# A change to a kernel

A Trainium2 kernel in raw Bass. Each change is traced through the code before it is run; then its result is given, and at the end why.

## The inputs

From the reference program:

~~~python
kernel_name = 'mk_audio_tower_d1_tok_audfeat512_r4_236433'
~~~

The reference program's inputs, by name, type and shape:

~~~text
x: float32 [16, 64, 750]
L0_tok_w1: float32 [202, 808]
L0_tok_b1: float32 [808]
L0_tok_w2: float32 [808, 128]
L0_tok_b2: float32 [128]
L0_attn_W_qkv: float32 [128, 1536]
L0_attn_W_out: float32 [512, 128]
L0_attn_b_out: float32 [128]
L0_ffn_Wr: float32 [128, 8]
L0_ffn_W1: float32 [8, 128, 512]
L0_ffn_b1: float32 [8, 512]
L0_ffn_W2: float32 [8, 512, 128]
L0_ffn_b2: float32 [8, 128]
~~~

## The kernel

This version passes the check below. Parts that the changes do not touch are left out, as marked.

~~~python
import math
from contextlib import ExitStack
import numpy as np
import concourse.bass as bass
from concourse import mybir
ds = bass.ds
class Tally:
    def __init__(self, sem):
        self.sem, self.base, self.k = sem, 0, 0
    def up(self, n=1):
        self.k += n
        return self.base + self.k
    def now(self):
        return self.base + self.k
    def enter(self, i, start, per):
        self.start, self.per, self.outer = start, per, self.base + self.k
        self.base, self.k = self.outer + (i - start) * per, 0
    def leave(self, trips):
        assert self.k == self.per, (self.k, self.per)
        self.base, self.k = self.outer + trips * self.per, 0
class Counts:
    def __init__(self, sems):
        self.t = {n: Tally(s) for n, s in sems.items()}
    def up(self, name, n=1):
        return self.t[name].up(n)
    def job(self, s):
        return s, self.t[f"slot{s}"].up()
    def enter(self, i, start, per):
        self.loop = per
        for n, k in per.items():
            self.t[n].enter(i, start, k)
    def leave(self, trips):
        for n in self.loop:
            self.t[n].leave(trips)
PLAN = [("score", 4), ("turn", 0), ("out", 1), ("turn", 1), ("relu", 2), ("score", 5), ("mix", 0),
        ("mix", 1), ("col1", 0), ("turn", 2), ("qk", 0), ("qk", 1), ("relu", 3), ("qk", 2), ("qk", 3),
        ("turn", 3), ("score", 6), ("score", 7), ("mix", 2), ("next", 0), ("next", 1), ("v", 0), ("mix", 3),
        ("next", 2), ("relu", 4), ("next", 3), ("v", 1), ("relu", 5), ("hid", 0), ("turn", 4), ("hid", 1),
# ... lines 39 to 45 stand in the diff
START = [("columns", 3), ("half phases", 1), ("col1", 0), ("real imaginary", 3), ("qk", 0),
# ... lines 47 to 53 stand in the diff
STEPS_BEFORE = tuple((s, d) for s in ("largest", "thresholds", "settle") for d in (0, 1))
STEPS_AFTER = (("residual", 1), "second norm")
# ... lines 56 to 60 left out
def walk(c, plan, skip=()):
    at = 0
    for kind, n in plan:
        job = None
        if kind not in NO_JOB:
            if kind not in skip and (kind, n) not in skip:
                job = c.job(at % 3)
# ... lines 68 to 73 stand in the diff
    n = {f"slot{s}": 0 for s in range(4)}
    at = 0
    for kind, k in PLAN:
        if kind not in NO_JOB:
# ... lines 78 to 82 left out
def audio_tower(nc, x, tok_w1, tok_b1, tok_w2, tok_b2, w_qkv, w_out, b_out, w_r, e_w1, e_b1, e_w2, e_b2,
# ... lines 84 to 87 left out
    P = 128
    B, CH, T = x.shape
    PATCH = 200
    S = -(-T // PATCH)
# ... lines 92 to 94 left out
    D = tok_w2.shape[1]
    MT = HID // P
# ... lines 97 to 99 left out
    ROWS = B * CH
    PARTS = ROWS * S // 1024
    NTOK = ROWS * S
    NT = NTOK // P
    G = NTOK // 512
    SEQ = NTOK // B
    HEADS = 8
# ... lines 107 to 112 stand in the diff
    TINY = 1e-36
# ... lines 114 to 120 stand in the diff
            return ctx.enter_context(nc.sbuf_tensor(name, shape, dt))
        def carve(name, words):
# ... lines 123 to 125 left out
                def cut(shape, dt=f32):
                    n = math.prod(shape[1:]) * (1 if dt != bf16 else 0.5)
                    lo = at[0]
                    at[0] += int(n)
                    assert at[0] <= words, (name, at[0])
                    v = area[0:shape[0], lo:at[0]]
                    if dt != f32:
                        v = v.bitcast(dt)
                    if len(shape) == 2:
                        return v
                    if len(shape) == 3:
                        return v.rearrange("p (a b) -> p a b", b=shape[2])
                    return v.rearrange("p (a b c) -> p a b c", b=shape[2], c=shape[3])
# ... lines 139 to 141 left out
        back = carve("back", 3 * NTOK)
        cut = front()
# ... lines 144 to 152 left out
        cut = front(16384)
# ... lines 154 to 158 left out
        cut = back()
# ... lines 160 to 169 left out
        wr = sb("wr", [P, E])
# ... lines 171 to 173 left out
        hid = sb("hid", [P, MT, 512])
# ... lines 175 to 183 left out
        cut = front()
# ... lines 185 to 190 left out
        o_t = cut([P, 4, SEQ])
        cut = back()
# ... lines 193 to 199 stand in the diff
        top = [sb(f"top{i}", [P, 8, 16]) for i in range(2)]
        csum = sb("csum", [P, 8, 16])
# ... lines 202 to 216 left out
        ident = sb("ident", [P, P])
# ... lines 218 to 222 left out
        BITS = 30
# ... lines 224 to 226 left out
        cut = front()
        pr = cut([P, E, NT])
        seg32 = cut([P, E, NT])
        sel = cut([P, E, NT], bf16)
        gt = cut([P, E, NT], bf16)
        eq = cut([P, E, NT], bf16)
# ... lines 233 to 238 left out
        rest = cut([P, E, NT])
        iota_r = sb("iota_r", [P, P])
        iota_p = sb("iota_p", [P, 1])
        met = [cut([P, E, NT], bf16) for k in range(3)]
# ... lines 243 to 255 left out
        slot_f = sb("slot_f", [P, CT])
        slot_w = cut([P, E, CT])
# ... lines 258 to 264 stand in the diff
        eb2 = [cut([P, D]) for i in range(2)]
        gather_at = [cut([P, CT], i32) for i in range(2)]
# ... lines 267 to 273 stand in the diff
                 "full0", "full1", "full2", "full3",
                 "free0", "free1", "free2", "free3",
                 "held", "pool_held",
                 "x_in", "zero_ok", "basis_in", "w1_in", "tok_w_in", "att_w_in", "const", "fold", "fold_used",
                 "re_ok", "im_ok", "sq_ok", "msq_ok",
                 "mag_ok", "ratio_ok", "atan_ok", "feat_ok", "ve_ok", "rstd_ok", "xn_ok",
                 "xn2_ok", "relu_ok", "tau_ok", "more_ok", "eights_ok", "csum_ok", "cand_ok", "thr_ok", "anymore_ok", "rows_out",
# ... lines 281 to 287 stand in the diff
        block = ctx.enter_context(nc.Block())
        def layernorm(v, c, tiles, to, between):
# ... lines 290 to 296 left out
            v.tensor_scalar(var_eps[:, :], mv[:, :, 1], EPS, None, ALU.add).then_inc(sems["ve_ok"], 1)
            between()
            v.wait_ge(sems["rstd_ok"], c.up("rstd_ok"))
# ... lines 300 to 304 left out
        def _(sp):
            c = Counts(sems)
            for n in ("free0", "free1", "free2", "free3", "fold_used", "rows_out"):
                sp.sem_inc(sems[n], 1)
            xr = x.rearrange("b c t -> (b c) t")
            def part_in(i):
                sp.wait_ge(sems["fold_used"], i + 1)
# ... lines 312 to 314 left out
            for w, lo in ((w1m, 0), (w1a, BINS)):
                for r0, r1 in ((0, 96), (96, BINS)):
                    sp.dma_start(w[r0:r1, :], tok_w1[lo + r0:lo + r1, :]).then_inc(sems["w1_in"], 16)
            part_in(1)
            sp.dma_start(b1c[:, 0:MT], tok_b1[0:MT * P].rearrange("(m p) -> p m", p=P),
                         allow_slow_non_contiguous=True).then_inc(sems["w1_in"], 16)
            sp.dma_start(w2t[:, 0:MT, :], tok_w2[0:MT * P, :].rearrange("(m p) d -> p m d", p=P))\
                .then_inc(sems["tok_w_in"], 16)
            for r0, r1 in HALVES:
                sp.dma_start(w2t[r0:r1, MT, :], tok_w2[MT * P:HID, :]).then_inc(sems["tok_w_in"], 16)
                sp.dma_start(b1c[r0:r1, MT:MT + 1], tok_b1[MT * P:HID].rearrange("(p a) -> p a", a=1))\
                    .then_inc(sems["w1_in"], 16)
            sp.wait_ge(sems["hid_zero"], 1)
            for i in range(2):
                sp.dma_start(plane[0][i * (NTOK // 2):(i + 1) * (NTOK // 2), :].rearrange("(p j) d -> p j d", p=P),
                             hid[:, 0:4, :].rearrange("p m (j d) -> p (m j) d", d=D)).then_inc(sems["plane0_in"], 16)
# ... lines 331 to 334 left out
            sp.dma_start(bob[:, :], b_out.partition_broadcast(P)).then_inc(sems["tok_w_in"], 16)
            part_in(3)
            sp.dma_start(wqkv[:, :], w_qkv).then_inc(sems["att_w_in"], 16)
# ... lines 338 to 351 stand in the diff
                sp.wait_ge(sems["ew_used"], e + 1)
                sp.dma_start(ew1[p][:, :], e_w1[e, :, :]).then_inc(sems[f"ew_in{p}"], 16)
                sp.dma_start(ew2[p][:, :, :], e_w2[e, :, :].rearrange("(k f) d -> f k d", f=P))\
                    .then_inc(sems[f"ew_in{p}"], 16)
                sp.dma_start(eb1[p][:, :], e_b1[e, :].rearrange("(k f) -> f k", f=P),
                             allow_slow_non_contiguous=True).then_inc(sems[f"ew_in{p}"], 16)
                sp.dma_start(eb2[p][:, :], e_b2[e, :].partition_broadcast(P)).then_inc(sems[f"ew_in{p}"], 16)
            def scattered(e):
# ... lines 360 to 372 stand in the diff
            for q in range(4):
                rows = slice(q * NT // 4, (q + 1) * NT // 4)
                sp.wait_ge(sems["z_used"], q + 2)
                sp.dma_start(orow[:, rows, :], h[:, rows, :]).then_inc(sems["out_ok"], 16)
            sp.wait_ge(sems["out_ok"], 64)
        @block.gpsimd
        def _(g):
            c = Counts(sems)
            g.memset(hid[:, 0:4, :], 0.0).then_inc(sems["hid_zero"], 1)
# ... lines 382 to 397 left out
            g.engine_nop().then_inc(sems["const"], 1)
            def power():
                g.wait_ge(sems["ve_ok"], c.up("ve_ok"))
                g.tensor_tensor(rstd[:, :], var_eps[:, :], minus_half[:, :], ALU.pow)\
                    .then_inc(sems["rstd_ok"], 1)
            def anymore(d):
                g.wait_ge(sems["more_ok"], c.up("more_ok"))
                g.sem_inc(sems["pool_held"], 1)
# ... lines 406 to 418 left out
            with g.Fori(0, G // 2 - 2) as r:
# ... lines 420 to 422 left out
                c.leave(G // 2 - 2)
            attention_round()
# ... lines 425 to 430 stand in the diff
            g.partition_all_reduce(all_sum[:, :], ex_sum[:, :], P, RADD).then_inc(sems["sm_ok"], 1)
            g.wait_ge(sems["ex_ok"], 1)
            g.tensor_copy(vals[:, :, :, 0], iota_r[:, 0:NT].unsqueeze(1).to_broadcast([P, E, NT]))
            g.tensor_copy(vals[:, :, :, 1], iota_p[:, :].unsqueeze(1).to_broadcast([P, E, NT]))
            g.wait_ge(sems["round_ok"], 1)
            g.tensor_tensor(rest[:, :, :], pr[:, :, :], vals[:, :, :, 2], ALU.subtract).then_inc(sems["rest_ok"], 1)
# ... lines 437 to 439 left out
            g.engine_nop().then_inc(sems["vals_ok"], 1)
            g.wait_ge(sems["rows_out"], 16 * G + 1)
            def gather(e, p, half=range(CT)):
                g.wait_ge(sems["slots_ok"], e + 1)
                g.wait_ge(sems["xg_used"], e + 1)
                g.sem_inc(sems["pool_held"], 1)
                for s in half:
                    g.indirect_dma_start(xg[p][:, s, :], None, rows2[:, :],
                                         bass.IndirectOffsetOnAxis(ap=gather_at[p][:, s:s + 1], axis=0))\
                        .then_inc(sems[f"xg_in{p}"], 16)
            def scatter(e):
                p = e % 2
                g.wait_ge(sems["y_ok"], e * 2 + 1)
                g.sem_inc(sems["pool_held"], 1)
                for s in range(CT):
                    if s == CT // 2:
# ... lines 456 to 463 stand in the diff
                                        plane[e - 1].rearrange("(p j) d -> p (j d)", p=P), accum_op=ALU.add,
                                        max_dma_last_dim=8192).then_inc(sems["acc"], 16)
                        g.wait_ge(sems["y_ok"], e * 2 + 2)
                        g.sem_inc(sems["pool_held"], 1)
                    g.indirect_dma_start(plane[e][:, :], bass.IndirectOffsetOnAxis(ap=add_at[p][:, s:s + 1], axis=0),
                                         y[p][:, s, :], None).then_inc(sems[f"y_out{p}"], 16)
# ... lines 470 to 482 stand in the diff
        def _(a):
            c = Counts(sems)
            a.dma_start(cosb[:, :], cos_c).then_inc(sems["basis_in"], 16)
            a.dma_start(sinb[:, :], sin_c).then_inc(sems["basis_in"], 16)
            def filled(job):
                a.wait_ge(sems[f"full{job[0]}"], job[1])
            def empty(job, dst, cols, func=ACT.Copy, **kw):
# ... lines 490 to 495 stand in the diff
                    for t in range(2):
                        last = a.activation(
                            dst[:, t * 512:(t + 1) * 512].rearrange("k (r s) -> k s r", s=S),
                            ps[s][0:k, t * 512:(t + 1) * 512].rearrange("k (s r) -> k s r", s=S), ACT.Copy)
                    last.then_inc(sems[f"free{s}"], 1)
            def real_imaginary(i):
# ... lines 502 to 509 left out
                a.activation(re_sq[:, :], ps[2][0:BINS, :], ACT.Square).then_inc(sems["free2"], 1)
                a.activation(im_sq[:, :], ps[3][0:BINS, :], ACT.Square).then_inc(sems["free3"], 1)
                a.drain().then_inc(sems["sq_ok"], 1)
            def magnitudes(i):
# ... lines 514 to 531 left out
            a.wait_ge(sems["plane0_in"], 32)
            def attention_round(t, p, plan=PLAN, skip=()):
                for kind, n, job in walk(c, plan, skip):
                    if kind in ("first", "hid"):
# ... lines 536 to 543 left out
                        last.then_inc(sems[f"free{job[0]}"], 1)
                    elif kind == "emb":
                        filled(job)
                        a.activation(emb[:, :].rearrange("p (b n) -> p b n", b=2),
                                     ps[job[0]][:, :].rearrange("p (b n) -> p b n", b=2)[:, :, 0:2 * D], ACT.Copy)\
                            .then_inc(sems[f"free{job[0]}"], 1)
                    elif kind == "out":
                        empty(job, att[n][:, :], 2 * D)
                    elif kind == "logit":
                        filled(job)
                        a.activation(lg[:, :, ds((t - 1) * 4, 4)].rearrange("p e j -> p j e"),
                                     ps[job[0]][:, 0:4 * E].rearrange("p (j e) -> p j e", e=E), ACT.Copy)\
                            .then_inc(sems[f"free{job[0]}"], 1)
                    elif kind == "columns":
                        columns(n)
                    elif kind == "real imaginary":
                        real_imaginary(n)
                    elif kind == "magnitudes":
# ... lines 562 to 571 stand in the diff
                    elif kind == "v":
                        empty(job, v_sb[1 - p][:, 2 * n:2 * n + 2, :].rearrange("p a n -> p (a n)"), 1024)
                    elif kind in ("score", "next"):
                        empty(job, sc[n][:, :, :].rearrange("p a n -> p (a n)"), 1024)
                    elif kind in ("relu", "relu next"):
                        a.wait_ge(sems["tau_ok"], (t + 1 if kind == "relu next" else t) * 4 + (n // 2 + 1))
                        for r in range(4):
                            a.activation(prob[n % 2][:, r, :], sc[n][:, r, :], ACT.Relu,
                                         bias=minus_tau[:, n // 2, n % 2 * 4 + r:n % 2 * 4 + r + 1])
# ... lines 581 to 593 left out
            attention_round(G - 3, 1)
            attention_round(G - 2, 0, skip=("hid", "emb"))
            attention_round(G - 1, 1, skip=BEFORE)
# ... lines 597 to 608 stand in the diff
            def expert_gelus(n, p):
# ... lines 610 to 627 stand in the diff
            mm = nc.tensor.matmul
            def slot(job):
                c.hidden.pop(job[0], None)
                t_.wait_ge(sems[f"free{job[0]}"], job[1])
                return ps[job[0]]
            def emptied(job):
                t_.wait_ge(sems[f"free{job[0]}"], job[1] + 1)
# ... lines 635 to 640 stand in the diff
                jobs = [c.job(s) for s in range(4)]
                for s, (src, k) in enumerate(((even, BINS), (odd, HALF - 1))):
                    t_.wait_ge(sems["fold"], c.up("fold"))
# ... lines 644 to 647 left out
                t_.wait_ge(sems["basis_in"], 32)
                for s, basis, cols in ((2, cosb, even_t), (3, sinb, odd_t)):
                    emptied(jobs[s - 2])
                    o = slot(jobs[s])
                    for q in range(2):
# ... lines 653 to 658 stand in the diff
                    if kind in ("first", "hid"):
                        g = t + 1 if kind == "first" else t + 2
                        if n == 0:
                            t_.wait_ge(sems["feat_ok"], g + 1)
# ... lines 663 to 674 left out
                    elif kind == "emb":
                        if plan is FIRST:
                            t_.wait_ge(sems["tok_w_in"], 16 * 6)
# ... lines 678 to 692 left out
                    elif kind in ("col1", "col2"):
                        src, ok, g = (xn, "xn_ok", t + 2) if kind == "col1" else (xn2, "xn2_ok", t)
                        t_.wait_ge(sems[ok], g)
# ... lines 696 to 699 left out
                        if kind == "col1":
                            columns = job
                        else:
                            columns2 = job
                    elif kind == "qk":
                        if n == 0:
                            emptied(columns)
                        if n == 0 and plan is START:
                            t_.wait_ge(sems["att_w_in"], 48)
# ... lines 709 to 736 left out
                    elif kind == "turn":
                        t_.wait_ge(sems["relu_ok"], t * 8 + (n + 1))
# ... lines 739 to 763 left out
                    elif kind == "out":
                        emptied(heads[n])
                        o = slot(job)
                        for it in range(2):
                            for k in range(4):
# ... lines 769 to 779 stand in the diff
                spectrum()
            t_.wait_ge(sems["w1_in"], 16 * 7)
# ... lines 782 to 792 left out
            def total(n, masks):
                job = c.job(0)
                o = slot(job)
                for k, mask in enumerate(masks):
                    t_.wait_ge(sems["cnt_in"], n + (k + 1))
                    rows = o[:, k * E * JB:(k + 1) * E * JB].rearrange("p (r j) -> p r j", j=JB)
# ... lines 799 to 810 stand in the diff
                if m is eq:
                    rows = o[:, E * NT:E * (NT + JB)].rearrange("p (r j) -> p r j", j=JB)
                    for j in range(0, NT, JB):
                        mm(rows, ones[:, :], gt[:, :, j:j + JB], start=(j == 0), stop=(j + JB == NT))
# ... lines 815 to 820 stand in the diff
                job = c.job(3)
                o = slot(job)
                for j in range(NT):
                    if quarters is not None and j % (NT // 4) == 0:
                        t_.wait_ge(sems["hot_quarter"], quarters + j // (NT // 4) + 1)
                    last = mm(o[:, 0:5 * CT], lo_hot[:, j, :], hi_val[:, j, :, :].rearrange("p v s -> p (v s)"),
                              start=(j == 0), stop=(j == NT - 1))
                done(job, last)
            def expert_columns(n, p):
                t_.wait_ge(sems[f"xg_in{p}"], (n + 1) * (16 * CT))
                job = c.job(2)
                o = slot(job)
# ... lines 833 to 840 stand in the diff
                jobs = []
                for m in range(F // P):
                    jobs.append(c.job(m % 2))
                    o = slot(jobs[-1])
                    for q in range(CAP // 512):
                        last = mm(o[:, q * 512:(q + 1) * 512], ew1[p][:, m * P:(m + 1) * P],
                                  xg_t[:, q * 512:(q + 1) * 512], start=True, stop=True)
                    done(jobs[-1], last)
                    if m == 1 and ahead is not None:
                        expert_slots(ahead)
                return jobs
            def expert_out(p, hidden):
                for job in hidden:
                    emptied(job)
                job = c.job(3)
                o = slot(job)
                for s in range(CT):
                    for k in range(F // P):
                        last = mm(o[:, s * D:(s + 1) * D], eh[:, k, s * P:(s + 1) * P], ew2[p][:, k, :],
                                  start=(k == 0), stop=(k == F // P - 1))
                    if s + 1 == CT // 2:
# ... lines 862 to 889 stand in the diff
            c = Counts(sems)
            def filled(job):
                v.wait_ge(sems[f"full{job[0]}"], job[1])
                return ps[job[0]]
            def emptied(job):
                v.wait_ge(sems[f"free{job[0]}"], job[1] + 1)
            def free(job, ins):
                ins.then_inc(sems[f"free{job[0]}"], 1)
            v.sem_inc(sems["ew_used"], 2)
# ... lines 899 to 916 left out
            def features(groups):
                for t in groups:
                    v.wait_ge(sems["atan_ok"], t + 1)
                    fa = f_ang[:, t * 512:(t + 1) * 512]
                    v.scalar_tensor_tensor(fa, fa, 2.0, f_cor[t // 2][:, t % 2 * 512:(t % 2 + 1) * 512],
                                           ALU.mult, ALU.add).then_inc(sems["feat_ok"], 1)
# ... lines 923 to 935 left out
            def ratios(i):
                part = slice(i * 1024, (i + 1) * 1024)
# ... lines 938 to 946 left out
                v.tensor_tensor(f_ang[:, part], m[:, :], den[:, :], ALU.mult).then_inc(sems["ratio_ok"], 1)
            def largest(d, jobs, heads=(0, 1)):
                for u in heads:
                    emptied(jobs[u])
                v.sem_inc(sems["held"], 1)
# ... lines 952 to 975 left out
            def laced_thresholds(d, after, job):
# ... lines 977 to 984 left out
                v.sem_inc(sems["held"], 1)
                v.max(top[after % 2][:, 0, 0:8], sc[2 * after][:, 0, :])
                v.wait_ge(sems["eights_ok"], c.up("eights_ok"))
# ... lines 988 to 992 left out
                v.wait_ge(sems["csum_ok"], c.up("csum_ok"))
# ... lines 994 to 996 left out
                v.wait_ge(sems["cand_ok"], c.up("cand_ok"))
                v.tensor_reduce(tau[:, d, :], cand[:, :, :], AX.X, ALU.max).then_inc(sems["thr_ok"], 1)
                v.max(top[after % 2][:, 3, 0:8], sc[2 * after][:, 3, :])
                v.wait_ge(sems["thr_ok"], c.up("thr_ok"))
# ... lines 1001 to 1053 left out
                v.sem_inc(sems["held"], 1)
# ... lines 1055 to 1102 left out
                v.sem_inc(sems["held"], 1)
# ... lines 1104 to 1107 left out
                v.wait_ge(sems["rows_out"], t * 16 + 1)
                v.sem_inc(sems["held"], 1)
                layernorm(v, c, h[:, ds(t * 4, 4), :], xn2, between).then_inc(sems["xn2_ok"], 1)
# ... lines 1111 to 1169 left out
            v.tensor_scalar(var_eps[:, :], mv[:, :, 1], EPS, None, ALU.add).then_inc(sems["ve_ok"], 1)
            v.wait_ge(sems["rows_out"], (G - 1) * 16 + 1)
            v.sem_inc(sems["held"], 1)
            v.wait_ge(sems["rstd_ok"], c.up("rstd_ok"))
# ... lines 1174 to 1176 left out
            last.then_inc(sems["xn2_ok"], 1)
# ... lines 1178 to 1191 left out
            v.tensor_tensor(lg[:, :, :], lg[:, :, :], over_tokens(all_max), ALU.subtract).then_inc(sems["ex_in"], 1)
            v.wait_ge(sems["ex_ok"], 1)
            v.tensor_reduce(ex_sum[:, :], pr[:, :, :], AX.X, ALU.add).then_inc(sems["sm_in"], 1)
# ... lines 1195 to 1197 left out
            v.tensor_tensor(pr[:, :, :], pr[:, :, :], over_tokens(all_sum), ALU.mult).then_inc(sems["pr_ok"], 1)
# ... lines 1199 to 1231 left out
            def ranks(mask):
                v.drain().then_inc(sems["rk_in"], 1)
                filled(c.job(0))
                if mask is eq:
                    v.tensor_reduce(above_thr[:, :], ps[0][:, E * NT:E * (NT + JB)].rearrange("p (r j) -> p r j", j=JB),
                                    AX.X, ALU.add)
                v.tensor_tensor_scan(flat(rank), flat(seg32), ps[0][:, 512:512 + E * NT], 0.0, ALU.mult, ALU.add)
                v.drain()
                if mask is eq:
                    v.tensor_scalar(wanted[:, :], above_thr[:, :], -1.0, float(CAP), ALU.mult, ALU.add)
                v.tensor_tensor(flat(rank), flat(rank), ps[0][:, 0:E * NT], ALU.add).then_inc(sems["free0"], 1)
                v.drain()
# ... lines 1244 to 1259 left out
            v.sem_inc(sems["held"], 1)
# ... lines 1261 to 1263 left out
            def one_hots(e, first=False, quarters=False):
# ... lines 1265 to 1284 left out
            def slots(n, p, first=False):
                e = n * 2 + p
                job = c.job(3)
                free(job, v.tensor_copy(parts[:, :, :].rearrange("p v s -> p (v s)"), filled(job)[:, 0:5 * CT]))
                v.drain()
                if not first:
                    v.wait_ge(sems[f"xg_in{p}"], n * (16 * CT))
                v.scalar_tensor_tensor(gather_at[p][:, :], parts[:, 0, :], float(P), parts[:, 1, :], ALU.mult, ALU.add)
                v.drain().then_inc(sems["slots_ok"], 1)
                v.tensor_tensor(parts[:, 2, :], parts[:, 2, :], parts[:, 3, :], ALU.add)
                v.scalar_tensor_tensor(slot_i[:, ds(e, 1), :].rearrange("p e s -> p (e s)"), parts[:, 1, :], float(NT),
                                       parts[:, 0, :], ALU.mult, ALU.add)
                v.drain()
                v.tensor_tensor(slot_w[:, ds(e, 1), :].rearrange("p e s -> p (e s)"), parts[:, 2, :], parts[:, 4, :],
                                ALU.add)
                v.drain()
            def weighted(n, p):
                e = n * 2 + p
                v.wait_ge(sems[f"ew_in{p}"], (n + 1) * 64)
                v.wait_ge(sems["y_free"], e + 1)
# ... lines 1305 to 1308 left out
                for half in range(2):
                    if half == 0:
                        v.wait_ge(sems["out_half"], e + 1)
                        v.sem_inc(sems["held"], 1)
                    else:
                        filled(job)
                        v.sem_inc(sems["held"], 1)
# ... lines 1316 to 1319 left out
                    weigh = v.tensor_tensor(y[p][:, s0:s1, :], o3,
                                            w[:, s0:s1].unsqueeze(2).to_broadcast([P, CT // 2, D]), ALU.mult)
                    if half == 1:
# ... lines 1323 to 1348 stand in the diff
            v.tensor_tensor(h[:, :, :], h[:, :, :], z[0][:, :, :], ALU.add).then_inc(sems["z_used"], 1)
            v.drain()
            for q in range(4):
                rows = slice(q * NT // 4, (q + 1) * NT // 4)
                v.wait_ge(sems[f"zq_in{q}"], 16)
                v.sem_inc(sems["held"], 1)
                v.tensor_tensor(h[:, rows, :], h[:, rows, :], z[1][:, rows, :], ALU.add)\
                    .then_inc(sems["z_used"], 1)
# ... lines 1357 to 1388 left out
~~~

## The check

Each version is built for the chip and then run in the instruction-level simulator with its race detector on. The run must end, and the outputs must be finite and agree with the reference within bounds. A version can fail by a data race, a semaphore race, a deadlock, NaN or inf, wrong values, a read of memory that it has not written, or a refusal by the build. The simulator fills memory that was never written with NaN and refuses most reads of bytes that still belong to an earlier tile.

## Change 1, to the kernel above

~~~diff
--- before.py
+++ after.py
@@ -39,7 +39,8 @@
         ("turn", 5), ("mix", 4), ("out", 0), ("col2", 0), ("mix", 5), ("relu", 6), ("relu", 7), ("logit", 0),
         ("hid", 2), ("turn", 6), ("hid", 3), ("turn", 7), ("relu next", 0), ("mix", 6), ("mix", 7),
         ("relu next", 1), ("emb", 1)]
-NO_JOB = ("mix", "relu", "relu next", "columns", "real imaginary", "magnitudes", "half phases")
+NO_JOB = ("mix", "relu", "relu next", "columns", "real imaginary", "magnitudes", "half phases",
+          "every hidden")
 BEFORE = ("hid", "emb", "col1", "qk", "v", "next", "relu next")
 AFTER = (("out", 1), ("col2", 0), ("logit", 0))
 FIRST = [("first", 0), ("first", 3), ("first", 2), ("first", 1), ("magnitudes", 2), ("emb", 0)]
@@ -47,7 +48,7 @@
          ("qk", 1), ("qk", 2), ("qk", 3), ("next", 0), ("next", 2), ("next", 1), ("half phases", 2),
          ("magnitudes", 3), ("hid", 0), ("v", 1), ("v", 0), ("next", 3), ("relu next", 0), ("hid", 1),
          ("relu next", 1), ("hid", 2), ("hid", 3), ("half phases", 3), ("emb", 1)]
-END = [("out", 1), ("col2", 0), ("logit", 0)]
+END = [("out", 1), ("every hidden", 0), ("col2", 0), ("logit", 0)]
 STEPS = [("residual", 1), ("second norm", 0), ("largest", 2), ("thresholds", 2), ("largest", 3), ("settle", 2),
          ("thresholds", 3), ("largest", 0), ("settle", 3), ("thresholds", 0),
          ("largest", 1), ("settle", 0), ("thresholds", 1), ("residual", 0), ("settle", 1), ("first norm", 0)]
@@ -68,6 +69,8 @@
             at += 1
         elif kind == "mix" and n % 4 == 0:
             c.heads = c.job(3)
+        elif kind == "every hidden":
+            job = c.job(3)
         if kind not in skip and (kind, n) not in skip:
             yield kind, n, job
 def per_round(rounds):
@@ -107,6 +110,7 @@
     INNER = HEADS * DH
     E = w_r.shape[1]
     F = e_w1.shape[2]
+    GE = E - 1
     CAP = min(1024, NTOK)
     CT = CAP // P
     EPS = 1e-5
@@ -114,7 +118,7 @@
     SIGN, PI_BITS = -2147483648, 0x40490FDB
     LOWEST = -3.0e38
     rows2 = nc.dram_tensor("rows2", (NTOK, D), f32, kind="Internal").ap()
-    plane = [nc.dram_tensor(f"plane{e}", (NTOK, D), f32, kind="Internal").ap() for e in range(E)]
+    plane = [nc.dram_tensor(f"plane{e}", (NTOK, D), f32, kind="Internal").ap() for e in range(GE)]
     ctx = ExitStack()
     with ctx:
         def sb(name, shape, dt=f32):
@@ -193,7 +197,8 @@
         cut([P, 2 * NTOK])
         sc2 = cut([P, 8, SEQ])
         prob_t = [cut([P, 4, SEQ]) for i in range(2)]
-        x2_t = sb("x2_t", [P, 512])
+        cut = back()
+        x2_all = cut([P, NTOK])
         emb = sb("emb", [P, 512])
         att = [sb(f"att{i}", [P, 2 * D]) for i in range(2)]
         xcur = sb("xcur", [P, 512])
@@ -258,7 +263,19 @@
         slot_i = cut([P, E, CT], i32)
         NZ = 2
         z = [cut([P, NT, D]) for i in range(NZ)]
-        cut = back()
+        every_y = z[1]
+        every_w = cut([P, NT])
+        eh = cut([P, F // P, CAP])
+        vh = [hid, cut([P, F // P, 512])]
+        cut = back(NTOK)
+        vw1 = cut([P, F])
+        vw2 = cut([P, F // P, D])
+        vb1 = cut([P, F // P])
+        vb2 = cut([3, D])
+        vb2_left = cut([3, D])
+        vb2_part = [cut([3, D], bf16) for i in range(3)]
+        vb2_one = cut([3, D], bf16)
+        vb2_sum = cut([3, D], bf16)
         ew1 = [cut([P, F]) for i in range(2)]
         ew2 = [cut([P, F // P, D]) for i in range(2)]
         eb1 = [cut([P, F // P]) for i in range(2)]
@@ -267,7 +284,7 @@
         add_at = [cut([P, CT], i32) for i in range(2)]
         xg = [cut([P, CT, D]) for i in range(2)]
         xg_t = cut([P, CAP])
-        eh = cut([P, F // P, CAP])
+        cut = back()
         y = [cut([P, CT, D]) for i in range(2)]
         ps = [ctx.enter_context(nc.psum_tensor(f"ps{i}", [P, 1024], f32)) for i in range(4)]
         names = ["slot0", "slot1", "slot2", "slot3",
@@ -281,7 +298,8 @@
                  "mx_in", "mx_ok", "ex_in", "ex_ok", "sm_in", "sm_ok", "pr_ok", "round_ok",
                  "rest_ok", "vals_ok", "cnt_in", "rk_in", "hot_ok", "hot_quarter",
                  "slots_ok", "ew_in0", "ew_in1", "xg_in0", "xg_in1", "xg_used", "y_ok", "out_half", "y_out0", "y_out1",
-                 "y_free", "ew_used", "hid_zero", "plane0_in", "planes_in", "acc", "issued", "z_in0", "z_used",
+                 "y_free", "ew_used", "hid_zero", "plane0_in", "planes_in", "acc", "issued",
+                 "every_w_in", "b2_ok", "every_y_ok", "every_ok", "z_in0", "z_used",
                  "zq_in0", "zq_in1", "zq_in2", "zq_in3", "out_ok"]
         sems = {n: None if n.startswith("slot") and n[4:].isdigit() else ctx.enter_context(nc.semaphore(n))
                 for n in names}
@@ -338,14 +356,23 @@
             sp.dma_start(wo[:, :, :], w_out.rearrange("(k p) d -> p k d", p=P)).then_inc(sems["att_w_in"], 16)
             sp.dma_start(wr[:, :], w_r).then_inc(sems["att_w_in"], 16)
             sp.wait_ge(sems["plane0_in"], 32)
-            for e in range(1, E):
+            for e in range(1, GE):
                 sp.dma_start(plane[e][:, :], plane[0][:, :]).then_inc(sems["planes_in"], 16)
-            with sp.Fori(0, G) as t:
-                c.enter(t, 0, {"xn2_ok": 1})
+            def rows_out(t):
                 sp.wait_ge(sems["xn2_ok"], c.up("xn2_ok"))
                 sp.dma_start(rows2[ds(t * 512, 512), :].rearrange("(j p) d -> p j d", p=P),
                              xn2[:, :, :]).then_inc(sems["rows_out"], 16)
-                c.leave(G)
+            with sp.Fori(0, G - 1) as t:
+                c.enter(t, 0, {"xn2_ok": 1})
+                rows_out(t)
+                c.leave(G - 1)
+            sp.dma_start(vw1[:, :], e_w1[E - 1, :, :]).then_inc(sems["every_w_in"], 16)
+            sp.dma_start(vw2[:, :, :], e_w2[E - 1, :, :].rearrange("(k f) d -> f k d", f=P))\
+                .then_inc(sems["every_w_in"], 16)
+            sp.dma_start(vb1[:, :], e_b1[E - 1, :].rearrange("(k f) -> f k", f=P),
+                         allow_slow_non_contiguous=True).then_inc(sems["every_w_in"], 16)
+            sp.dma_start(vb2[:, :], e_b2[E - 1, :].partition_broadcast(3)).then_inc(sems["every_w_in"], 16)
+            rows_out(G - 1)
             orow = out.rearrange("b s d -> (b s) d").rearrange("(j p) d -> p j d", p=P)
             def weights_in(e):
                 p = e % 2
@@ -360,13 +387,13 @@
                 sp.wait_ge(sems[f"y_out{e % 2}"], (e // 2 + 1) * (16 * CT))
             for e in range(2):
                 weights_in(e)
-            for e in range(2, E):
+            for e in range(2, GE):
                 weights_in(e)
-            for e in range(E - 2, E):
+            for e in range(GE - 2, GE):
                 scattered(e)
-                if e < E - 1:
+                if e < GE - 1:
                     sp.dma_start(z[0][:, :, :], plane[e].rearrange("(p j) d -> p j d", p=P)).then_inc(sems["z_in0"], 16)
-            last = plane[E - 1].rearrange("(p j) d -> p j d", p=P)
+            last = plane[GE - 1].rearrange("(p j) d -> p j d", p=P)
             for q in range(4):
                 rows = slice(q * NT // 4, (q + 1) * NT // 4)
                 sp.dma_start(z[1][:, rows, :], last[:, rows, :]).then_inc(sems[f"zq_in{q}"], 16)
@@ -425,6 +452,24 @@
             attention_round(("hid", "emb"))
             attention_round(BEFORE)
             power()
+            g.wait_ge(sems["every_w_in"], 64)
+            left = vb2
+            for n in range(3):
+                g.tensor_copy(vb2_part[n][:, :], left[:, :])
+                g.drain()
+                if n < 2:
+                    g.tensor_tensor(vb2_left[:, :], left[:, :], vb2_part[n][:, :], ALU.subtract)
+                    left = vb2_left
+                    g.drain()
+            g.tensor_tensor(vb2_sum[:, :], vb2_part[0][:, :], ident[0:3, 0:1].to_broadcast([3, D]), ALU.mult)
+            for n in range(1, 3):
+                g.tensor_tensor(vb2_part[n][:, :], vb2_part[n][:, :], ident[0:3, n:n + 1].to_broadcast([3, D]), ALU.mult)
+                g.drain()
+                g.tensor_tensor(vb2_sum[:, :], vb2_sum[:, :], vb2_part[n][:, :], ALU.add)
+                g.drain()
+            g.memset(vb2_one[:, :], 1.0)
+            g.drain()
+            g.engine_nop().then_inc(sems["b2_ok"], 1)
             g.wait_ge(sems["mx_in"], 1)
             g.partition_all_reduce(all_max[:, :], lg_max[:, :], P, RMAX).then_inc(sems["mx_ok"], 1)
             g.wait_ge(sems["sm_in"], 1)
@@ -456,8 +501,11 @@
                         if e:
                             g.wait_ge(sems[f"y_out{1 - p}"], ((e - 1) // 2 + 1) * (16 * CT))
                             g.sem_inc(sems["y_free"], 1)
-                        if 0 < e < E - 1:
-                            if e > 1:
+                        if 0 < e < GE - 1:
+                            if e == 1:
+                                g.wait_ge(sems["every_ok"], 1)
+                                g.sem_inc(sems["pool_held"], 1)
+                            else:
                                 g.wait_ge(sems["acc"], (e - 1) * 16)
                                 g.sem_inc(sems["pool_held"], 1)
                             g.dma_start(h[:, :, :].rearrange("p j d -> p (j d)"),
@@ -470,13 +518,11 @@
             g.sem_inc(sems["y_free"], 2)
             for e in range(4):
                 gather(e, e % 2)
-            g.wait_ge(sems["planes_in"], 16 * (E - 1))
-            for e in range(E - 5):
+            g.wait_ge(sems["planes_in"], 16 * (GE - 1))
+            for e in range(GE - 4):
                 scatter(e)
                 gather(e + 4, e % 2)
-            scatter(E - 5)
-            gather(E - 1, 1)
-            for e in range(E - 4, E):
+            for e in range(GE - 4, GE):
                 scatter(e)
             g.engine_nop().then_inc(sems["issued"], 1)
         @block.scalar
@@ -490,6 +536,14 @@
                 filled(job)
                 s = job[0]
                 a.activation(dst, ps[s][:, 0:cols], func, **kw).then_inc(sems[f"free{s}"], 1)
+            def every_gelu(i, part, job):
+                filled(job)
+                s = job[0]
+                for q in range(2):
+                    m = part * 2 + q
+                    last = a.activation(vh[i % 2][:, m, :], ps[s][:, q * 512:(q + 1) * 512], ACT.Gelu,
+                                        bias=vb1[:, m:m + 1])
+                last.then_inc(sems[f"free{s}"], 1)
             def columns(i):
                 for s, (k, dst) in enumerate(((BINS, even_t), (HALF - 1, odd_t))):
                     filled(c.job(s))
@@ -562,10 +616,13 @@
                         magnitudes(n)
                     elif kind == "half phases":
                         half_phases(n)
+                    elif kind == "every hidden":
+                        a.wait_ge(sems["every_w_in"], 64)
+                        every_gelu(0, 0, job)
                     elif kind == "col1":
                         empty(job, xcur[:, :], 512)
                     elif kind == "col2":
-                        empty(job, x2_t[:, :], 512)
+                        empty(job, x2_all[:, ds((t - 1) * 512, 512)], 512)
                     elif kind == "qk":
                         empty(job, qk[1 - p][:, 2 * n:2 * n + 2, :].rearrange("p a n -> p (a n)"), 1024,
                               scale=DH ** -0.5 if n < 2 else 1.0)
@@ -597,12 +654,37 @@
             attention_round(G, 0, END)
             a.wait_ge(sems["ex_in"], 1)
             a.activation(pr[:, :, :], lg[:, :, :], ACT.Exp).then_inc(sems["ex_ok"], 1)
-            for n, (part, ok) in enumerate(((pr, "pr_ok"), (rest, "rest_ok"))):
+            def halved(n, part, ok):
                 a.wait_ge(sems[ok], 1)
                 a.activation(half16[:, :, :], part[:, :, :], ACT.Copy)
                 a.drain()
                 a.activation(vals[:, :, :, 2 + n], half16[:, :, :], ACT.Copy)
                 a.drain().then_inc(sems["round_ok"], 1)
+            def every_out(i):
+                empty(c.job(2), every_y[:, i * 4:(i + 1) * 4, :].rearrange("p j d -> p (j d)"), 512)
+            halved(0, pr, "pr_ok")
+            every_gelu(0, 1, c.job(3))
+            every_gelu(1, 0, c.job(2))
+            every_gelu(1, 1, c.job(1))
+            every_out(0)
+            every_gelu(2, 0, c.job(3))
+            every_gelu(2, 1, c.job(1))
+            halved(1, rest, "rest_ok")
+            every_out(1)
+            every_gelu(3, 0, c.job(3))
+            every_gelu(3, 1, c.job(1))
+            every_out(2)
+            every_gelu(4, 0, c.job(3))
+            every_gelu(4, 1, c.job(1))
+            every_out(3)
+            every_gelu(5, 0, c.job(3))
+            every_gelu(5, 1, c.job(1))
+            every_out(4)
+            c.up("slot3", 1)
+            every_gelu(6, 0, c.job(3))
+            every_gelu(6, 1, c.job(1))
+            every_out(5)
+            a.drain().then_inc(sems["every_y_ok"], 1)
             c.up("slot0", BITS // 2 + 2)
             def expert_columns():
                 empty(c.job(2), xg_t[:, :], 1024)
@@ -610,18 +692,19 @@
                 a.wait_ge(sems[f"ew_in{p}"], (n + 1) * 64)
                 for m in range(F // P):
                     empty(c.job(m % 2), eh[:, m, :], 1024, ACT.Gelu, bias=eb1[p][:, m:m + 1])
+            expert_columns()
+            expert_gelus(0, 0)
+            expert_columns()
             c.up("slot3", 2)
-            expert_columns()
-            with a.Fori(0, E // 2 - 1) as n:
-                c.enter(n, 0, {"slot0": 4, "slot1": 4, "slot2": 2, "slot3": 4})
-                for p in range(2):
-                    expert_gelus(n, p)
+            every_gelu(7, 0, c.job(3))
+            every_gelu(7, 1, c.job(1))
+            every_out(6)
+            every_out(7)
+            a.drain().then_inc(sems["every_y_ok"], 1)
+            for e in range(1, GE):
+                expert_gelus(e // 2, e % 2)
+                if e + 1 < GE:
                     expert_columns()
-                c.up("slot3", 4)
-                c.leave(E // 2 - 1)
-            expert_gelus(E // 2 - 1, 0)
-            expert_columns()
-            expert_gelus(E // 2 - 1, 1)
         @block.tensor
         def _(t_):
             c = Counts(sems)
@@ -635,6 +718,7 @@
             def done(job, ins):
                 ins.then_inc(sems[f"full{job[0]}"], 1)
             c.hidden = {}
+            c.every = {}
             t_.sem_inc(sems["xg_used"], 2)
             t_.wait_ge(sems["const"], 1)
             def spectrum():
@@ -653,6 +737,31 @@
                         last = mm(o[0:BINS, q * 512:(q + 1) * 512], basis[:, :], cols[:, q * 512:(q + 1) * 512],
                                   start=True, stop=True)
                     done(jobs[s], last)
+            def every_hidden(i, part, job=None):
+                job = job or c.job((2 if i == 1 else 3) if part == 0 else (1 if i else 3))
+                c.every[i, part] = job
+                o = slot(job)
+                for q in range(2):
+                    m = part * 2 + q
+                    last = mm(o[:, q * 512:(q + 1) * 512], vw1[:, m * P:(m + 1) * P],
+                              x2_all[:, i * 512:(i + 1) * 512], start=True, stop=True)
+                done(job, last)
+            def every_out(i, half):
+                if half == 0:
+                    if i == 0:
+                        t_.wait_ge(sems["b2_ok"], 1)
+                    for part in range(2):
+                        emptied(c.every[i, part])
+                    c.every_o = c.job(2)
+                    slot(c.every_o)
+                    mm(ps[2][:, 0:512].rearrange("p (j d) -> p j d", d=D), vb2_one[:, :],
+                       vb2_sum[:, :].unsqueeze(1).to_broadcast([3, 4, D]), start=True, stop=False)
+                for j in (0, 1) if half == 0 else (2, 3):
+                    for k in range(F // P):
+                        last = mm(ps[2][:, j * D:(j + 1) * D], vh[i % 2][:, k, j * P:(j + 1) * P], vw2[:, k, :],
+                                  start=False, stop=(j == 3 and k == F // P - 1))
+                if half == 1:
+                    done(c.every_o, last)
             def attention_round(t, p, plan=PLAN, skip=()):
                 qkv, turned, heads = [], {}, {1: (3, c.t["slot3"].now())}
                 for kind, n, job in walk(c, plan, skip):
@@ -769,11 +878,14 @@
                                 last = mm(o[:, it * D:(it + 1) * D], o_t[:, k, it * P:(it + 1) * P], wo[:, k, :],
                                           start=(k == 0), stop=(k == 3))
                         done(job, last)
+                    elif kind == "every hidden":
+                        t_.wait_ge(sems["every_w_in"], 64)
+                        every_hidden(0, 0, job)
                     elif kind == "logit":
                         emptied(columns2)
                         o = slot(job)
                         for j in range(4):
-                            last = mm(o[:, j * E:(j + 1) * E], x2_t[:, j * P:(j + 1) * P], wr[:, :],
+                            last = mm(o[:, j * E:(j + 1) * E], x2_all[:, (t - 1) * 512 + j * P:(t - 1) * 512 + (j + 1) * P], wr[:, :],
                                       start=True, stop=True)
                         done(job, last)
             for _ in range(PARTS - 1):
@@ -799,12 +911,38 @@
                     for j in range(0, NT, JB):
                         last = mm(rows, ones[:, :], mask[:, :, j:j + JB], start=(j == 0), stop=(j + JB == NT))
                 done(job, last)
-            with t_.Fori(0, BITS // 10) as n:
-                c.enter(n, 0, {"slot0": 5})
-                for k in range(5):
-                    total(n * 15 + 3 * k, met)
-                c.leave(BITS // 10)
-            for n, m in enumerate((eq, sel)):
+            every_hidden(0, 1)
+            every_hidden(1, 0)
+            total(0, met)
+            total(3, met)
+            every_hidden(1, 1)
+            total(6, met)
+            every_out(0, 0)
+            total(9, met)
+            every_out(0, 1)
+            total(12, met)
+            every_hidden(2, 0)
+            total(15, met)
+            every_hidden(2, 1)
+            total(18, met)
+            every_out(1, 0)
+            total(21, met)
+            every_out(1, 1)
+            total(24, met)
+            every_hidden(3, 0)
+            total(27, met)
+            every_hidden(3, 1)
+            total(30, met)
+            every_out(2, 0)
+            total(33, met)
+            every_out(2, 1)
+            total(36, met)
+            every_hidden(4, 0)
+            total(39, met)
+            every_hidden(4, 1)
+            total(42, met)
+            every_out(3, 0)
+            def ranks(n, m):
                 t_.wait_ge(sems["rk_in"], n + 1)
                 job = c.job(0)
                 o = slot(job)
@@ -815,6 +953,12 @@
                 mm(o[:, 0:E * NT], not_before[:, :], m[:, :, :].rearrange("p e j -> p (e j)"), start=True, stop=True)
                 done(job, mm(o[:, 512:512 + E * NT], ones[:, :], m[:, :, :].rearrange("p e j -> p (e j)"),
                              start=True, stop=True))
+            ranks(0, eq)
+            every_out(3, 1)
+            ranks(1, sel)
+            every_hidden(5, 0)
+            every_hidden(5, 1)
+            every_out(4, 0)
             def expert_slots(e, quarters=None):
                 if quarters is None:
                     t_.wait_ge(sems["hot_ok"], e + 1)
@@ -833,8 +977,9 @@
                 for s in range(CT):
                     last = nc.tensor.transpose(o[:, s * P:(s + 1) * P], xg[p][:, s, :], ident[:, :])
                 done(job, last)
-            def columns_used():
-                emptied((2, c.t["slot2"].now()))
+                return job
+            def columns_used(job):
+                emptied(job)
                 t_.sem_inc(sems["xg_used"], 1)
             def expert_hidden(n, p, ahead=None):
                 t_.wait_ge(sems[f"ew_in{p}"], (n + 1) * 64)
@@ -862,28 +1007,31 @@
                         last.then_inc(sems["out_half"], 1)
                 done(job, last)
             expert_slots(0, quarters=0)
+            every_out(4, 1)
+            every_hidden(6, 0)
             expert_slots(1, quarters=4)
-            expert_columns(0, 0)
-            columns_used()
+            every_hidden(6, 1)
+            every_out(5, 0)
+            every_out(5, 1)
+            columns_used(expert_columns(0, 0))
             hidden = expert_hidden(0, 0, 2)
-            expert_columns(0, 1)
+            columns = expert_columns(0, 1)
+            every_hidden(7, 0)
+            every_hidden(7, 1)
+            every_out(6, 0)
             expert_slots(3)
-            columns_used()
+            every_out(6, 1)
+            columns_used(columns)
             expert_out(0, hidden)
-            with t_.Fori(0, (E - 4) // 2) as n:
-                c.enter(n, 0, {"slot0": 4, "slot1": 4, "slot2": 2, "slot3": 4})
-                for p in (1, 0):
-                    hidden = expert_hidden(n + (1 - p), p)
-                    expert_columns(n + 1, 1 - p)
-                    expert_slots(n * 2 + (5 - p))
-                    columns_used()
-                    expert_out(p, hidden)
-                c.leave((E - 4) // 2)
-            for e in range(E - 3, E):
+            every_out(7, 0)
+            every_out(7, 1)
+            for e in range(1, GE):
                 hidden = expert_hidden(e // 2, e % 2)
-                if e + 1 < E:
-                    expert_columns((e + 1) // 2, (e + 1) % 2)
-                    columns_used()
+                if e + 1 < GE:
+                    columns = expert_columns((e + 1) // 2, (e + 1) % 2)
+                    if e + 3 < GE:
+                        expert_slots(e + 3)
+                    columns_used(columns)
                 expert_out(e % 2, hidden)
         @block.vector
         def _(v):
@@ -1323,26 +1471,39 @@
                         free(job, weigh)
                         v.sem_inc(sems["ew_used"], 1)
                     v.drain().then_inc(sems["y_ok"], 1)
+            def every_added(groups):
+                for j in range(groups.start * 4, groups.stop * 4):
+                    v.scalar_tensor_tensor(h[:, j, :], every_y[:, j, :], every_w[:, j:j + 1], h[:, j, :],
+                                           ALU.mult, ALU.add)
+            c.up("slot3", 5)
             one_hots(0, first=True)
             slots(0, 0, first=True)
+            c.up("slot3", 1)
             one_hots(1, quarters=True)
             slots(0, 1, first=True)
-            for p in range(2):
-                one_hots(2 + p)
-                slots(1, p)
+            one_hots(2)
+            slots(1, 0)
+            c.up("slot3", 1)
+            one_hots(3)
+            slots(1, 1)
+            v.tensor_tensor(every_w[:, :], pr[:, E - 1, :], sel[:, E - 1, :], ALU.mult)
+            v.wait_ge(sems["every_y_ok"], 1)
+            v.drain()
+            every_added(range(0, 6))
             weighted(0, 0)
-            with v.Fori(0, (E - 4) // 2) as n:
-                c.enter(n, 0, {"slot3": 4})
-                for p in range(2):
-                    one_hots(n * 2 + (4 + p))
-                    slots(n + 2, p)
-                    weighted(n + p, 1 - p)
-                c.leave((E - 4) // 2)
-            for e in range(E - 3, E):
+            v.wait_ge(sems["every_y_ok"], 2)
+            v.sem_inc(sems["held"], 1)
+            every_added(range(6, 8))
+            v.drain().then_inc(sems["every_ok"], 1)
+            for e in range(4, GE):
+                one_hots(e)
+                slots(e // 2, e % 2)
+                weighted((e - 3) // 2, (e - 3) % 2)
+            for e in range(GE - 3, GE):
                 weighted(e // 2, e % 2)
             v.wait_ge(sems["issued"], 1)
             v.sem_inc(sems["held"], 1)
-            v.wait_ge(sems["acc"], 16 * (E - 2))
+            v.wait_ge(sems["acc"], 16 * (GE - 2))
             v.sem_inc(sems["held"], 1)
             v.wait_ge(sems["z_in0"], 16)
             v.sem_inc(sems["held"], 1)
~~~

### Trace

1. Hunks in order.
- NO_JOB, END and walk: a new kind "every hidden" takes a job on slot 3.
- GE = E-1; there are GE planes.
- x2_t (512 columns) becomes x2_all, the first NTOK words of back.
- every_y aliases z[1]. every_w, eh and vh[1] go to front. vw1, vw2, vb1 and the vb2 parts sit at back+NTOK, followed by ew, xg and xg_t. y goes to back+0.
- New semaphores: every_w_in, b2_ok, every_y_ok, every_ok.
- SP: the last rows_out is peeled and four weight loads come before it.
- Pool: the bias is split, and scatter and gather are bounded by GE.
- Scalar and tensor: dense passes for expert E-1 are interleaved by hand.
- Vector: every_added, slot 3 skips, unrolled loops.

2. Sizes. The code gives `range(0, 6)` and `range(6, 8)` for groups, so G=8, NTOK=4096, NT=32. back holds 12288 words. With D=128 and F=512, the new block is 512+512+4+128+128+3·64+64+64 = 1604, ending at 5700. ew1, ew2, eb1, eb2, gather_at and add_at bring it to 8044. xg (2048) and xg_t (1024) end at 11116, below 12288. y takes 0..2047. The front total cannot be formed because its lines are left out; cut asserts it.

3. Does x2_all overwrite live data? The old layout skipped `cut([P, 2 * NTOK])`, so two NTOK feature arrays live there during attention. Round t writes columns of group t-1, while hid reads group t+2 (`g = t + 1 if kind == "first" else t + 2`). At round 1 group 0 is written; its features were read before that. At round 4 group 3 is written, and it was read at round 1. At END (t=8) group 7 is written, read at round 5. Scalar's col2 waits for a full count that tensor posts after those matmuls, and the Trainium skill's TensorE page states that matmuls complete in program order. The exact carve of those feature arrays is left out. On the printed layout nothing live is overwritten.

4. Weight loads at 4096..5699. SP issues them after xn2_ok reaches 7, meaning group 6 is normalised. The last hid read (group 7, round 5) precedes that through out and the residual. sc2 and prob_t start at 8192. ew still comes after rows_out(G-1) and ends at 8044. xg crosses 8192, but gathers wait for `16 * G + 1`.

5. Slot 3 jobs after END in tensor order: hidden (0,1), (2,0), (3,0), (4,0), (5,0), slots(0), hidden (6,0), slots(1), slots(2), hidden (7,0), slots(3), expert_out(0). Vector skips 5, takes slots(0), skips 1, takes two, skips 1, takes slots(3), then weighted. They match. Scalar: four gelus up to (4,0), then (5,0), `c.up("slot3", 1)`, (6,0), `c.up("slot3", 2)`, (7,0). That matches too. The END job itself reaches vector only if vector walks END; those lines are left out.

6. Slot 2 in tensor: hidden (1,0), out 0..5, columns 0, columns 1, out 6, out 7, columns 2. Scalar: gelu(1,0), out 0..5, two expert_columns, out 6, out 7, expert_columns after gelus(1). Equal. Slot 1: (1,1) to (6,1), expert 0 m=1 and m=3, then (7,1) on both sides. Slot 0: totals 0,3,..,42 are 15, plus two ranks, against `BITS // 2 + 2` = 17.

7. Are vh buffers overwritten too early? gelu(2,0) writes vh[0] after scalar's every_out(0), whose full follows all reads of vh[0]. gelu(3) follows out(1), gelu(4) out(2), gelu(5) out(3), gelu(6) out(4), gelu(7) out(5). In the other direction tensor waits `emptied(c.every[i, part])` before reading. Closed both ways. hid's last feature use is emb of group 7, whose PSUM scalar itself drained earlier.

8. PSUM in every_out. The bias matmul has start=True over columns 0:512 of ps[2], one bank, all 128 partitions; the rest use start=False. Between the halves tensor runs total (ps[0]), ranks (ps[0]) or expert_slots(3) (ps[3]). Nothing else touches that bank, so no first_mm clears its bits. The bias operands are [3,128] and [3,4,128], both bf16 from partition 0: legal. `ident[0:3, n:n+1]` keeps part n on partition n only, so summing over K=3 gives high+middle+low parts. Pool drains between dependent steps, touches no PSUM, and every three-row operand lies in core 0's partitions.

9. x2_all as stationary operand with a bound `(t - 1) * 512 + j * P`: stop minus start is P. Group 7 is available because logit runs `emptied(columns2)` before the later every_hidden(7).

10. Deadlock? Tensor's out(0,0) needs b2_ok: pool gets it from every_w_in, which needs only xn2_ok 7. Scalar's halved(1) waits for rest_ok, which pool posts after round_ok 1 from halved(0). Vector's bisection needs totals; those lie behind gelus that need pr_ok only. Pool gather(3) needs slots_ok 4 and xg_used 4. slots(1,1) needs expert_slots(3), which needs gelu(7,0) and out(6,0); scalar reaches them after gelus(0,0). columns_used(columns) then gives xg_used 4.

11. Vector waits for every_y_ok 1, which needs out(5) before expert_columns(0,0); expert_slots(1) before it needs one_hots(1), already issued. The second wait comes after weighted(0,0), whose expert_out(0) precedes every_out(7). Pool's scatter(1) waits for every_ok, which vector posts before weighted(1) second half. scatter(0) needs only y_ok 1 and 2. gather(4) needs one_hots(4), after every_ok, and xg_used 5 from expert 1's iteration. No cycle.

12. Counts to GE. Gathers: 4 + (GE-4). expert_slots: 0..3 plus e+3 for e up to GE-4, ending at GE-1. weighted: 0, 1..GE-4, GE-3..GE-1. acc covers e=1..GE-2, which is GE-2 increments adding planes 0..GE-3; z[0] and z[1] take the last two. planes_in: GE-1 loads. Each matches its wait.

13. h and z[1]. every_added updates h before every_ok, and pool's first accumulating DMA waits for it. The DMA page warns about an accumulate beside another access; vector next touches h after acc. SP overwrites z[1] only after the last y_out, which pool issued after every_ok. Tokens: h[:, j] and pr[:, e, j] both mean token j·128+p, and every_out i, j gives token i·512+j·128+p. every_w is drained before use; sel is final after ranks. y overlays x2 groups 0-3, read long before weighted(0,0).

14. eh: gelus(1) waits for hidden(1), issued after expert_out(0). xg_t is rewritten only after gelus of the previous expert.

15. No fault stands on the printed lines. The riskiest new access is x2_all over the feature arrays, closed by hid running at `t + 2` while col2 writes `(t - 1) * 512`. The remaining doubt is vector's unseen walk of END and the unseen front carve. The forecast is a pass.

Verdict before the run: it passes the check (chance of passing: 77 in 100).

### Result

The version passed the check. It also gave the right result on a Trainium2 chip.

## Why change 1 passed

A near version deadlocked:

~~~text
DeadlockException: Deadlock detected!
simulate(): machine quiescent with 26 timeline(s) still parked — deadlock:
  core 0 I-12092: parked on SemWait { wait: SyncWait { sync_type: semaphore, id: 106, ant_name: Some("free2"), wait_mode: sem_ge_imm, wait_value: Some(82), wait_reg: None }, receive_overhead_ns: 11 }
  core 0 I-126: parked on SemWait { wait: SyncWait { sync_type: semaphore, id: 165, ant_name: Some("ew_used"), wait_mode: sem_ge_imm, wait_value: Some(3), wait_reg: None }, receive_overhead_ns: 0 }
[cut]
~~~

From that version to this one (the hunks that bear on the fault; 4 others are left out):

~~~diff
--- before.py
+++ after.py
@@ -49,5 +49,5 @@
          ("magnitudes", 3), ("hid", 0), ("v", 1), ("v", 0), ("next", 3), ("relu next", 0), ("hid", 1),
          ("relu next", 1), ("hid", 2), ("hid", 3), ("half phases", 3), ("emb", 1)]
-END = [("out", 1), ("every hidden", 0), ("every hidden", 1), ("col2", 0), ("logit", 0)]
+END = [("out", 1), ("every hidden", 0), ("col2", 0), ("logit", 0)]
 STEPS = [("residual", 1), ("second norm", 0), ("largest", 2), ("thresholds", 2), ("largest", 3), ("settle", 2),
          ("thresholds", 3), ("largest", 0), ("settle", 3), ("thresholds", 0),
@@ -71,5 +71,5 @@
             c.heads = c.job(3)
         elif kind == "every hidden":
-            job = c.job((3, 1)[n])
+            job = c.job(3)
         if kind not in skip and (kind, n) not in skip:
             yield kind, n, job
@@ -611,5 +618,6 @@
                         half_phases(n)
                     elif kind == "every hidden":
-                        c.every[0, n] = job
+                        a.wait_ge(sems["every_w_in"], 64)
+                        every_gelu(0, 0, job)
                     elif kind == "col1":
                         empty(job, xcur[:, :], 512)
@@ -653,37 +661,27 @@
                 a.activation(vals[:, :, :, 2 + n], half16[:, :, :], ACT.Copy)
                 a.drain().then_inc(sems["round_ok"], 1)
-            def every_gelu(i, part, s):
-                job = c.every[i, part] if (i, part) in c.every else c.job(s)
-                filled(job)
-                for q in range(2):
-                    m = part * 2 + q
-                    last = a.activation(vh[i % 2][:, m, :], ps[s][:, q * 512:(q + 1) * 512], ACT.Gelu,
-                                        bias=vb1[:, m:m + 1])
-                last.then_inc(sems[f"free{s}"], 1)
             def every_out(i):
                 empty(c.job(2), every_y[:, i * 4:(i + 1) * 4, :].rearrange("p j d -> p (j d)"), 512)
             halved(0, pr, "pr_ok")
-            a.wait_ge(sems["every_w_in"], 64)
-            every_gelu(0, 0, 3)
-            every_gelu(0, 1, 1)
-            every_gelu(1, 0, 2)
-            every_gelu(1, 1, 1)
+            every_gelu(0, 1, c.job(3))
+            every_gelu(1, 0, c.job(2))
+            every_gelu(1, 1, c.job(1))
             every_out(0)
-            every_gelu(2, 0, 3)
-            every_gelu(2, 1, 1)
+            every_gelu(2, 0, c.job(3))
+            every_gelu(2, 1, c.job(1))
             halved(1, rest, "rest_ok")
             every_out(1)
-            every_gelu(3, 0, 3)
-            every_gelu(3, 1, 1)
+            every_gelu(3, 0, c.job(3))
+            every_gelu(3, 1, c.job(1))
             every_out(2)
-            every_gelu(4, 0, 3)
-            every_gelu(4, 1, 1)
+            every_gelu(4, 0, c.job(3))
+            every_gelu(4, 1, c.job(1))
             every_out(3)
-            every_gelu(5, 0, 3)
-            every_gelu(5, 1, 1)
+            every_gelu(5, 0, c.job(3))
+            every_gelu(5, 1, c.job(1))
             every_out(4)
             c.up("slot3", 1)
-            every_gelu(6, 0, 3)
-            every_gelu(6, 1, 1)
+            every_gelu(6, 0, c.job(3))
+            every_gelu(6, 1, c.job(1))
             every_out(5)
             a.drain().then_inc(sems["every_y_ok"], 1)
@@ -741,5 +739,5 @@
                     done(jobs[s], last)
             def every_hidden(i, part, job=None):
-                job = job or c.job((2 if i == 1 else 3) if part == 0 else 1)
+                job = job or c.job((2 if i == 1 else 3) if part == 0 else (1 if i else 3))
                 c.every[i, part] = job
                 o = slot(job)
@@ -883,5 +881,5 @@
                     elif kind == "every hidden":
                         t_.wait_ge(sems["every_w_in"], 64)
-                        every_hidden(0, n, job)
+                        every_hidden(0, 0, job)
                     elif kind == "logit":
                         emptied(columns2)
@@ -914,4 +912,5 @@
                         last = mm(rows, ones[:, :], mask[:, :, j:j + JB], start=(j == 0), stop=(j + JB == NT))
                 done(job, last)
+            every_hidden(0, 1)
             every_hidden(1, 0)
             total(0, met)
~~~

The easiest place to break is `END`. In `walk`, a job takes slot `at % 3`, so `out`, `col2` and `logit` of `END` fall on slots 0, 1 and 2. The new hidden job takes `c.job(3)`, a slot that no other `END` job uses. Scalar also frees it inside the walk with `every_gelu(0, 0, job)`. Part 1 comes only after `END`, as `every_hidden(0, 1)` on slot 3.

The near version put `("every hidden", 1)` on slot 1, just before `col2`, while scalar only stored the job. Its `every_gelu(0, 1, 1)` came after `halved(0, pr, "pr_ok")`. That closes a cycle: tensor's `slot(job)` for `col2` waits on `free1`, the gelu that frees it waits on `pr_ok`, and `pr_ok` needs the logits, which need `col2`.

The message fits. The wait on `free2` for 82 is likely a wait for the evacuated logit job. `ew_used` for 3 is SP's `weights_in(2)`: vector adds 2 at the start, and the third increment comes from the first `weighted`, never reached. The `free1` wait itself is not in the printed part.

The rule comes from the code: a slot is reused only after its evacuation, so that evacuation must not depend on the next job of the slot.

The trace in hindsight. Steps 5, 6 and 10 carry the forecast, but step 5 counts only jobs "after END", and no step tests slot reuse inside `END`, where the near version hung.

Step 10 is false in "gelus that need pr_ok only". `every_out(2, 0)` stands before `total(33, met)`, and its `slot(c.every_o)` waits until scalar's `every_out(1)` has emptied slot 2. That evacuation follows `halved(1, rest, "rest_ok")`, so the totals from 33 on need `rest_ok` too. The same step shows that pool posts `rest_ok` without the totals, so no cycle arises.

Step 8's "or expert_slots(3)" is incomplete: `expert_slots(0, quarters=0)` also runs between the halves of group 4. It uses slot 3, so the bank claim stands.

Steps 2, 3 and 5 left doubts on the front carve, the feature layout and vector's walk of `END`; the pass settles them for the simulator, and the chip result was right too.

To carry over. When a job is inserted into a rotating PSUM slot plan, find the next job on that slot and check that the inserted job's evacuation, at its place in the consumer's program, does not wait for anything that next job produces.
